# A change to a kernel

A Trainium2 kernel in Tile for eight cores. Each change is traced through the code before it is run; then its result is given, and at the end why.

## The inputs

From the reference program:

~~~python
kernel_name = 'mk_decoder_postln_d1_seqx_r8_1b9ce9'
~~~

The reference program's inputs, by name, type and shape, before any split over the cores:

~~~text
x: bfloat16 [32, 64, 512]
ctx_4096: bfloat16 [32, 64, 512]
mask_BxSxS2_ff1: bfloat16 [32, 64, 64]
L0_attn_Wq: bfloat16 [512, 512]
L0_attn_bq: bfloat16 [512]
L0_attn_Wk: bfloat16 [512, 512]
L0_attn_bk: bfloat16 [512]
L0_attn_Wv: bfloat16 [512, 512]
L0_attn_bv: bfloat16 [512]
L0_attn_Wo: bfloat16 [512, 512]
L0_attn_bo: bfloat16 [512]
L0_xattn_wq: bfloat16 [512, 4096]
L0_xattn_wk: bfloat16 [512, 1024]
L0_xattn_wv: bfloat16 [512, 1024]
L0_xattn_wo: bfloat16 [4096, 512]
L0_ffn_gate_w: bfloat16 [16, 512]
L0_ffn_bias: bfloat16 [16]
L0_ffn_Wg: bfloat16 [16, 256, 512]
L0_ffn_Wu: bfloat16 [16, 256, 512]
L0_ffn_Wd: bfloat16 [16, 512, 256]
L0_ffn_Sg: bfloat16 [256, 512]
L0_ffn_Su: bfloat16 [256, 512]
L0_ffn_Sd: bfloat16 [512, 256]
~~~

## The kernel

This version passes the check below.

~~~python
import math
from contextlib import nullcontext
import numpy as np
import ml_dtypes
import concourse.bass as bass
import concourse.tile as tile
from concourse import mybir
BF = mybir.dt.bfloat16
F32 = mybir.dt.float32
AF = mybir.ActivationFunctionType
ALU = mybir.AluOpType
AX = mybir.AxisListType
ALL = [list(range(8))]
CORES = ("core_a", "core_b", "hbm")
NEG = -1e30
EPS = 1e-5
def input_shard_spec():
    s = (CORES, None, None)
    return {
        "x": s,
        "ctx_4096": s,
        "mask_BxSxS2_ff1": s,
        "L0_ffn_Wg": s,
        "L0_ffn_Wu": s,
        "L0_ffn_Wd": s,
    }
def _tables():
    bf = ml_dtypes.bfloat16
    ident = np.eye(128, dtype=np.float32)
    q = np.arange(128)[:, None] % 64
    k = np.arange(64)[None, :]
    causal = np.where(k <= q, 0.0, NEG).astype(np.float32)
    inv = 1.0 / 10000.0 ** (np.arange(0, 128, 2, dtype=np.float32) / 128)
    ang = inv[:, None].astype(np.float32) * np.arange(64, dtype=np.float32)[None, :]
    cos = np.concatenate([np.cos(ang)] * 2, 0)
    sin = np.concatenate([np.sin(ang)] * 2, 0)
    cb = np.concatenate([ident, causal, cos, -sin, sin], 1).astype(bf)
    par = (np.arange(128) // 16) % 2
    cf = np.concatenate([ident, (par == 0)[:, None], (par == 1)[:, None]], 1).astype(np.float32)
    return cb, cf
def bc(ap, dim, n):
    ap = ap.unsqueeze(dim)
    sh = list(ap.shape)
    sh[dim] = n
    return ap.broadcast_to(sh)
def kernel(tc, ins, outs):
    nc = tc.nc
    ins = {k: v[tuple(slice(None) for _ in v.shape)] for k, v in ins.items()}
    outs = [o[tuple(slice(None) for _ in o.shape)] for o in outs]
    V, S, P, G = nc.vector, nc.scalar, nc.tensor, nc.gpsimd
    cbn, cfn = _tables()
    cb_d = nc.inline_tensor(cbn, "const_bf")
    cf_d = nc.inline_tensor(cfn, "const_f32")
    KB = 1024
    ET = mybir.EngineType
    with (
        tc.sbuf_pool(name="big", bufs=1) as big,
        tc.sbuf_pool(name="cst", bufs=1) as cst,
        tc.sbuf_pool(name="act", bufs=1) as act,
        tc.sbuf_pool(name="wk", bufs=2) as wkp,
        tc.psum_pool(name="ps", bufs=8) as psp,
    ):
        def ps(name="b", dt=F32):
            return psp.tile([128, 512] if dt == F32 else [128, 1024], dt, tag="ps", name=name)
        warm = big.tile([128, 512], BF, offset=96 * KB, name="warm")
        V.memset(warm[:], 1.0)
        wp = ps("warm")
        for _ in range(9):
            P.matmul(wp[:], warm[:, 0:128], warm[:], start=True, stop=True)
        xf = ins["x"].flatten_outer_dims()
        cxf = ins["ctx_4096"].flatten_outer_dims()
        cb = cst.tile([128, 384], BF, name="cb")
        nc.scalar.dma_start(out=cb[:], in_=cb_d[:, :])
        ident = cb[:, 0:128]
        causal = cb[:, 128:192]
        cosT = cb[:, 192:256]
        sinT = cb[:, 256:384].rearrange("p (a k) -> p a k", a=2)
        wT = {}
        for i, nm in enumerate(("q", "k", "v", "o")):
            wT[nm] = big.tile([128, 4, 512], BF, offset=i * 4 * KB, name="wT_" + nm)
        xT = big.tile([128, 4, 256], BF, offset=84 * KB, name="xT")
        cT = big.tile([128, 4, 256], BF, offset=86 * KB, name="cT")
        def tload(dst, src):
            nc.sync.dma_start_transpose(dst, src)
        tload(wT["q"][:], ins["L0_attn_Wq"])
        bqk = cst.tile([128, 128], BF, name="bqk")
        G.memset(bqk[:], 0.0)
        nc.scalar.dma_start(out=bqk[0:4, :], in_=ins["L0_attn_bq"].rearrange("(o p) -> o p", p=128))
        tload(xT[:], xf)
        nc.scalar.dma_start(out=bqk[4:8, :], in_=ins["L0_attn_bk"].rearrange("(o p) -> o p", p=128))
        tload(wT["k"][:], ins["L0_attn_Wk"])
        cf = cst.tile([128, 130], F32, name="cf")
        nc.scalar.dma_start(out=cf[:], in_=cf_d[:, :])
        tload(wT["v"][:], ins["L0_attn_Wv"])
        bvb = cst.tile([128, 512], BF, name="bvb")
        nc.scalar.dma_start(out=bvb[:], in_=ins["L0_attn_bv"].partition_broadcast(128))
        tload(cT[:], cxf)
        wk = big.tile([128, 4, 1024], BF, offset=24 * KB, name="wk")
        nc.sync.dma_start(out=wk[:], in_=ins["L0_xattn_wk"].rearrange("(c p) n -> p c n", p=128))
        tload(wT["o"][:], ins["L0_attn_Wo"])
        wv = big.tile([128, 4, 1024], BF, offset=32 * KB, name="wv")
        nc.sync.dma_start(out=wv[:], in_=ins["L0_xattn_wv"].rearrange("(c p) n -> p c n", p=128))
        mk = act.tile([128, 2, 64], BF, name="mk")
        nc.sync.dma_start(
            out=mk[:], in_=ins["mask_BxSxS2_ff1"].flatten_outer_dims().rearrange("(t p) k -> p t k", p=128)
        )
        xn = big.tile([128, 2, 512], BF, offset=80 * KB, name="xn")
        nc.sync.dma_start(out=xn[:], in_=xf.rearrange("(t p) d -> p t d", p=128))
        bob = cst.tile([128, 512], BF, tag="bob", name="bob")
        nc.sync.dma_start(out=bob[:], in_=ins["L0_attn_bo"].partition_broadcast(128))
        ebb = cst.tile([128, 16], BF, name="ebb")
        nc.sync.dma_start(out=ebb[:], in_=ins["L0_ffn_bias"].partition_broadcast(128))
        wq = []
        wqd = ins["L0_xattn_wq"].rearrange("(c p) n -> p c n", p=128)
        for g, off in enumerate((48, 56, 64, 72)):
            wq.append(big.tile([128, 4, 1024], BF, offset=off * KB, name=f"wq{g}"))
        def load_wq(g):
            nc.sync.dma_start(out=wq[g][:], in_=wqd[:, :, g * 1024:(g + 1) * 1024])
        wod = ins["L0_xattn_wo"].rearrange("(h p) d -> p h d", p=128)
        wos = [big.tile([128, 16, 512], BF, offset=96 * KB, name="wo0"), None]
        def load_wo(i):
            if i:
                wos[1] = big.tile([128, 16, 512], BF, offset=112 * KB, name="wo1")
            nc.sync.dma_start(out=wos[i][:], in_=wod[:, i * 16:(i + 1) * 16, :])
        myT = big.tile([128, 2, 3, 1024], BF, offset=134 * KB, name="myT")
        moe = [None, None]
        shw = big.tile([128, 3, 1024], BF, offset=128 * KB, name="shw")
        def cpv(out, in_):
            nc.any.tensor_copy(out, in_)
        def cps(out, in_):
            nc.any.tensor_copy(out, in_)
        evn = [0]
        def alt(out, in_):
            evn[0] += 1
            (cpv if evn[0] % 2 else cps)(out, in_)
        xres = act.tile([128, 2, 512], F32, name="xres")
        x1 = xres
        x2 = xres
        x1T = act.tile([128, 2, 4, 128], BF, name="x1T")
        x2T = x1T
        mh = cst.tile([128, 1], F32, name="mh")
        bcol = cst.tile([128, 8], F32, name="bcol")
        def ln_stats(src):
            st = wkp.tile([128, 6], F32, tag="st", name="st")
            V.bn_stats(st[:], src)
            mv = wkp.tile([128, 2], F32, tag="mv", name="mv")
            V.bn_aggr(mv[:], st[:])
            ve = wkp.tile([128, 1], F32, tag="ve", name="ve")
            V.tensor_scalar(ve[:], mv[:, 1:2], EPS, None, ALU.add)
            rs = wkp.tile([128, 1], F32, tag="rs", name="rs")
            G.tensor_tensor(rs[:], ve[:], mh[:], ALU.pow)
            return mv, rs
        SA = [dict(), dict()]
        so = lambda t, off: int((112 + 7.5 * t + off) * KB)
        def s_q(t):
            d = SA[t]
            qps = ps("qps")
            P.matmul(qps[:].rearrange("p (o k) -> p o k", o=4), bqk[:], bc(ident[:, 0:4], 2, 128),
                     start=True, stop=False, skip_group_check=True)
            for o in range(4):
                for c in range(4):
                    P.matmul(qps[:, o * 128:(o + 1) * 128], wT["q"][:, c, o * 128:(o + 1) * 128],
                             xT[:, c, t * 128:(t + 1) * 128], start=False, stop=(c == 3), skip_group_check=True)
            d["qT"] = qT = big.tile([128, 4, 128], BF, offset=so(t, 0), name=f"qT{t}")
            S.copy(qT[:], qps[:].rearrange("p (o k) -> p o k", o=4))
        def s_k(t):
            d = SA[t]
            kps = ps("kps")
            P.matmul(kps[:].rearrange("p (o k) -> p o k", o=4), bqk[:], bc(ident[:, 4:8], 2, 128),
                     start=True, stop=False, skip_group_check=True)
            for o in range(4):
                for c in range(4):
                    P.matmul(kps[:, o * 128:(o + 1) * 128], wT["k"][:, c, o * 128:(o + 1) * 128],
                             xT[:, c, t * 128:(t + 1) * 128], start=False, stop=(c == 3), skip_group_check=True)
            d["kEO"] = kEO = big.tile([128, 4, 2, 2, 64], BF, offset=so(t, 2), name=f"kEO{t}")
            for pr in range(2):
                S.activation(kEO[:, :, :, pr, :], kps[:].rearrange("p (o h k) -> p o h k", o=4, h=2), AF.Copy,
                             scale=cf[:, 128 + pr:129 + pr])
        def s_v(t):
            d = SA[t]
            vps = ps("vps")
            for c in range(4):
                P.matmul(vps[:], xT[:, c, t * 128:(t + 1) * 128], wT["v"][:, c, :], start=(c == 0), stop=(c == 3))
            Va = d["Va"] = big.tile([128, 32, 17], BF, offset=so(t, 4), name=f"Va{t}")
            G.memset(Va[:, :, 16:17], 1.0)
            V.tensor_tensor(Va[:, :, 0:16], vps[:].rearrange("p (h d) -> p h d", d=16),
                            bvb[:].rearrange("p (h d) -> p h d", d=16), ALU.add)
        def s_sc(t, mm):
            d = SA[t]
            if mm == 0:
                d["Pm"] = big.tile([128, 4, 8, 64], BF, offset=(40 + 4 * t) * KB, name=f"Pm{t}")
                d["mx"] = wkp.tile([128, 4, 8], F32, tag="mx", name="mx")
            qT, kEO, Pm, mx = d["qT"], d["kEO"], d["Pm"], d["mx"]
            sc = {}
            for m in (2 * mm, 2 * mm + 1):
                sc[m] = ps("sc")
                P.matmul(sc[m][:].rearrange("p (h k) -> p h k", k=64), ident, bc(causal, 1, 8),
                         start=True, stop=False, skip_group_check=True)
            for c in range(4):
                for hb in range(2):
                    for m in sc:
                        P.matmul(sc[m][hb * 64:(hb + 1) * 64, c * 128:(c + 1) * 128],
                                 qT[32 * m:32 * m + 32, c, hb * 64:(hb + 1) * 64],
                                 kEO[32 * m:32 * m + 32, c, hb, :, :].rearrange("p a k -> p (a k)"),
                                 start=False, stop=True, skip_group_check=True)
            for m in sc:
                v = sc[m][:].rearrange("p (h k) -> p h k", k=64)
                V.reduce_max(mx[:, m, :], v, axis=AX.X)
                V.tensor_tensor(Pm[:, m], v, bc(mx[:, m, :], 2, 64), ALU.subtract)
                S.activation(Pm[:, m], Pm[:, m], AF.Exp, scale=0.25)
        def s_tr(t, mm, ev):
            d = SA[t]
            if mm == 0:
                d["PT"] = big.tile([128, 4, 8, 64], BF, offset=(88 + 4 * t) * KB, name=f"PT{t}")
                d["att"] = big.tile([128, 512], BF, offset=so(t, 5.25), name=f"att{t}")
            Pm, PT = d["Pm"], d["PT"]
            pt = ps("pt", BF)
            for i in range(16):
                for hb in range(2):
                    r = slice(hb * 64, hb * 64 + 64)
                    P.transpose(pt[r, i * 64:(i + 1) * 64], Pm[r, mm * 2 + i // 8, i % 8, :], ident[r, hb * 64:hb * 64 + 64])
            ev(PT[:, 2 * mm:2 * mm + 2], pt[:].rearrange("p (m c k) -> p m c k", m=2, c=8))
        def s_pv(t, mm):
            d = SA[t]
            PT, att = d["PT"], d["att"]
            ov = ps("o0")
            for c in range(4):
                for m2 in range(2):
                    for a in range(2):
                        for hb in range(2):
                            r = slice(hb * 64, hb * 64 + 64)
                            m = mm * 2 + m2
                            i = c * 4 + m2 * 2 + a
                            P.matmul(ov[r, i * 17:(i + 1) * 17], PT[r, m, c * 2 + a, :],
                                     d["Va"][r, c * 8 + m * 2 + a, :], start=True, stop=True)
            o = ov[:, 0:272].rearrange("p (c x d) -> p c x d", c=4, x=4)
            rs = wkp.tile([128, 4, 4], F32, tag="rsm", name="rsm")
            V.reciprocal(rs[:], o[:, :, :, 16])
            V.tensor_tensor(att[:].rearrange("p (c n x d) -> p n c x d", c=4, n=2, x=4)[:, mm],
                            o[:, :, :, 0:16], bc(rs[:], 3, 16), ALU.mult)
        def s_at(t):
            d = SA[t]
            aT = d["aT"] = big.tile([128, 4, 128], BF, offset=so(t, 1), name=f"aT{t}")
            pt = ps("pat", BF)
            for c in range(4):
                P.transpose(pt[:, c * 128:(c + 1) * 128], d["att"][:, c * 128:(c + 1) * 128], ident)
            S.copy(aT[:], pt[:, 0:512].rearrange("p (c k) -> p c k", c=4))
        def s_wo(t):
            d = SA[t]
            op = ps("op")
            for c in range(4):
                P.matmul(op[:], d["aT"][:, c, :], wT["o"][:, c, :], start=(c == 0), stop=(c == 3))
            xp = wkp.tile([128, 512], F32, tag="xp", name="xp")
            V.tensor_tensor(xp[:], op[:], xres[:, t, :], ALU.add)
            mv, rs = ln_stats(xp[:])
            d["xb"] = xb = wkp.tile([128, 512], BF, tag="xb", name="xb", bufs=1)
            V.tensor_scalar(xb[:], xp[:], mv[:, 0:1], rs[:], ALU.subtract, ALU.mult)
            V.tensor_scalar(x1[:, t, :], xp[:], mv[:, 0:1], rs[:], ALU.subtract, ALU.mult)
        def s_x1(t):
            pt = ps("pxt", BF)
            for c in range(4):
                P.transpose(pt[:, c * 128:(c + 1) * 128], SA[t]["xb"][:, c * 128:(c + 1) * 128], ident)
            S.copy(x1T[:, t], pt[:, 0:512].rearrange("p (c k) -> p c k", c=4))
        def rope(Aps, Bps, dst):
            ab = wkp.tile([128, 2, 8, 64], BF, tag="ab", name="ab")
            S.copy(ab[:, 0], Aps.rearrange("p (n k) -> p n k", k=64))
            S.copy(ab[:, 1], Bps.rearrange("p (n k) -> p n k", k=64))
            m1 = wkp.tile([128, 2, 8, 64], BF, tag="m1", name="m1", bufs=1)
            m2 = wkp.tile([128, 2, 8, 64], BF, tag="m2", name="m2", bufs=1)
            V.tensor_tensor(m1[:].rearrange("p a n k -> p (a n) k"), ab[:].rearrange("p a n k -> p (a n) k"),
                            bc(cosT, 1, 16), ALU.mult)
            V.tensor_tensor(m2[:], ab[:, ::-1], bc(sinT, 2, 8), ALU.mult)
            V.tensor_tensor(dst, m1[:].rearrange("p a n k -> p a (n k)"), m2[:].rearrange("p a n k -> p a (n k)"), ALU.add)
        kAB = act.tile([128, 2, 2, 4, 128], BF, name="kAB")
        VAs = [big.tile([128, 1024], BF, offset=(150 + 2 * t) * KB, name=f"VA{t}") for t in range(2)]
        mb = act.tile([128, 2, 64], BF, name="mb")
        def c_k(t):
            tok = slice(t * 128, (t + 1) * 128)
            A, B = ps("ka"), ps("kb")
            for half, dst in ((0, A), (1, B)):
                for g in range(4):
                    for c in range(4):
                        for i in range(2):
                            o = g * 256 + i * 128 + half * 64
                            P.matmul(dst[i * 64:(i + 1) * 64, g * 128:(g + 1) * 128], wk[:, c, o:o + 64],
                                     cT[:, c, tok], start=(c == 0), stop=(c == 3))
            rope(A[:], B[:], kAB[:, t].rearrange("p a g k -> p a (g k)"))
        def c_v(t, nh):
            tok = slice(t * 128, (t + 1) * 128)
            vp = ps("vp")
            for c in range(4):
                P.matmul(vp[:], cT[:, c, tok], wv[:, c, nh * 512:(nh + 1) * 512], start=(c == 0), stop=(c == 3))
            S.copy(VAs[t][:, nh * 512:(nh + 1) * 512], vp[:])
        def tl_moe(j, i):
            src = ins["L0_ffn_" + ("Wg", "Wu", "Wd")[i]][j]
            tload(myT[:, j, i].rearrange("p (c r) -> p c r", c=(4, 4, 2)[i]), src)
        def tl_sh(i):
            tload(shw[:, i].rearrange("p (c r) -> p c r", c=(4, 4, 2)[i]), ins["L0_ffn_" + ("Sg", "Su", "Sd")[i]])
        def bcast(j):
            moe[j] = big.tile([128, 8, 3, 1024], BF, offset=48 * j * KB, name=f"moe{j}")
            with tc.collective(replica_groups=ALL, shared_outs=[moe[j][:]], sems=1) as cc:
                src = myT[:, j].rearrange("p a b -> p (a b)")
                dst = moe[j][:].rearrange("p r a b -> p r (a b)")
                cc.remote_dma_broadcast_einops(dst, src, remote_sem=cc.sems[0], repeat="R p f -> S p R f")
                cc.wait_inc(cc.sems[0], 16, acquire=[moe[j][:]])
        gwT = cst.tile([128, 4, 16], F32, name="gwT")
        ebf = cst.tile([128, 16], F32, name="ebf")
        cwbs = [None, None]
        wops = [None, None]
        U = {}
        def x_q(t, g):
            d = U.setdefault((t, g // 2), dict(q=[None, None]))
            A, B = ps("qa"), ps("qb")
            for half, dst in ((0, A), (1, B)):
                for j in range(4):
                    for c in range(4):
                        for i in range(2):
                            o = i * 512 + j * 128 + half * 64
                            P.matmul(dst[i * 64:(i + 1) * 64, j * 128:(j + 1) * 128],
                                     wq[g][:, c, o:o + 64], x1T[:, t, c, :], start=(c == 0), stop=(c == 3))
            q = wkp.tile([128, 2, 4, 128], BF, tag=f"q{g % 2}", name="q")
            rope(A[:], B[:], q[:].rearrange("p a g k -> p a (g k)"))
            d["q"][g % 2] = q
        def x_sc(t, gp):
            d = U[t, gp]
            sc = []
            for rr in range(2):
                s = ps("xsc")
                P.matmul(s[:].rearrange("p (h k) -> p h k", k=64), ident, bc(mb[:, t], 1, 8),
                         start=True, stop=False, skip_group_check=True)
                sc.append(s)
            for g2 in range(2):
                g = gp * 2 + g2
                for j in range(4):
                    for half in range(2):
                        for hb in range(2):
                            for rr in range(2):
                                i = g2 * 4 + j
                                P.matmul(sc[rr][hb * 64:(hb + 1) * 64, i * 64:(i + 1) * 64],
                                         d["q"][g2][rr * 64:(rr + 1) * 64, half, j, hb * 64:(hb + 1) * 64],
                                         kAB[rr * 64:(rr + 1) * 64, t, half, g, hb * 64:(hb + 1) * 64],
                                         start=False, stop=(half == 1), skip_group_check=True)
            d["Pm"] = Pm = wkp.tile([128, 2, 8, 64], BF, tag="xPm", name="xPm")
            mx = wkp.tile([128, 2, 8], BF, tag="xmx", name="xmx")
            sm = wkp.tile([128, 2, 8], F32, tag="xsm", name="xsm")
            rc = wkp.tile([128, 2, 8], F32, tag="xrc", name="xrc")
            for rr in range(2):
                v = sc[rr][:].rearrange("p (h k) -> p h k", k=64)
                V.tensor_reduce(mx[:, rr, :], v, axis=AX.X, op=ALU.max, negate=True)
                P.matmul(v, ident, bc(mx[:, rr, :], 2, 64), start=False, stop=True, skip_group_check=True)
                S.activation(Pm[:, rr], v, AF.Exp, scale=1.0 / math.sqrt(128.0))
            for rr in range(2):
                V.reduce_sum(sm[:, rr, :], Pm[:, rr], axis=AX.X)
                V.reciprocal(rc[:, rr, :], sm[:, rr, :])
                G.tensor_tensor(Pm[:, rr], Pm[:, rr], bc(rc[:, rr, :], 2, 64), ALU.mult)
        def x_tr(t, gp):
            d = U[t, gp]
            d["PT"] = PT = wkp.tile([128, 2, 8, 64], BF, tag="xPT", name="xPT")
            pt = ps("xpt", BF)
            for rr in range(2):
                for i in range(8):
                    for hb in range(2):
                        r = slice(hb * 64, hb * 64 + 64)
                        P.transpose(pt[r, (rr * 8 + i) * 64:(rr * 8 + i + 1) * 64], d["Pm"][r, rr, i, :],
                                    ident[r, hb * 64:hb * 64 + 64])
            for rr in range(2):
                (cpv if rr else cps)(PT[:, rr], pt[:, rr * 512:(rr + 1) * 512].rearrange("p (i k) -> p i k", i=8))
        def x_pv(t, g):
            d = U[t, g // 2]
            PT = d["PT"]
            oT = wkp.tile([128, 2, 4, 2, 64], BF, tag="oT", name="oT")
            ov = [ps("xo0"), ps("xo1")]
            for rr in range(2):
                kv = 2 * g + rr
                for hb in range(2):
                    r = slice(hb * 64, hb * 64 + 64)
                    P.matmul(ov[hb][:, rr * 256:(rr + 1) * 256].rearrange("p (j k) -> p j k", j=4),
                             VAs[t][r, kv * 128:(kv + 1) * 128], PT[r, rr, (g % 2) * 4:(g % 2) * 4 + 4, :],
                             start=True, stop=True)
            for hb in range(2):
                (cpv if hb else cps)(oT[:, :, :, hb, :], ov[hb][:].rearrange("p (r j k) -> p r j k", r=2, j=4))
            d["oT", g % 2] = oT
        def x_wo(t, g):
            d = U[t, g // 2]
            if g == 0:
                wops[t] = psp.tile([128, 512], F32, tag="ps", name="wop")
            for rr in range(2):
                for j in range(4):
                    h = (2 * g + rr) * 4 + j
                    P.matmul(wops[t][:], d["oT", g % 2][:, rr, j].rearrange("p a k -> p (a k)"),
                             wos[h // 16][:, h % 16, :], start=(h == 0), stop=(h == 31))
        R = [dict(), dict()]
        def x_ln(t):
            xp = wkp.tile([128, 512], F32, tag="xp", name="xp2")
            V.tensor_tensor(xp[:], wops[t][:], x1[:, t, :], ALU.add)
            mv, rs = ln_stats(xp[:])
            V.tensor_scalar(x2[:, t, :], xp[:], mv[:, 0:1], rs[:], ALU.subtract, ALU.mult)
        def x_t2(t):
            pt = ps("p2t")
            for c in range(4):
                P.transpose(pt[:, c * 128:(c + 1) * 128], x2[:, t, c * 128:(c + 1) * 128], cf[:, 0:128])
            x2f = R[t]["x2f"] = wkp.tile([128, 4, 128], F32, tag="xp", name="x2f")
            S.copy(x2f[:], pt[:].rearrange("p (c k) -> p c k", c=4))
            V.tensor_copy(x2T[:, t], pt[:].rearrange("p (c k) -> p c k", c=4))
        def r_gate(t):
            lp = ps("lp")
            for c in range(4):
                P.matmul(lp[:, 0:16], R[t]["x2f"][:, c, :], gwT[:, c, :], start=(c == 0), stop=(c == 3))
            th = wkp.tile([128, 16], F32, tag="th", name="th")
            S.activation(th[:], lp[:, 0:16], AF.Tanh, scale=0.5)
            sg = wkp.tile([128, 16], F32, tag="sgm", name="sgm")
            V.tensor_scalar(sg[:], th[:], 0.5, 0.5, ALU.mult, ALU.add)
            V.tensor_tensor(sg[:], sg[:], ebf[:], ALU.add)
            m8 = wkp.tile([128, 8], F32, tag="m8", name="m8")
            V.max(m8[:], sg[:])
            s4 = wkp.tile([128, 1], F32, tag="s4", name="s4")
            V.reduce_sum(s4[:], m8[:, 0:4], axis=AX.X)
            V.tensor_scalar(s4[:], s4[:], 1e-20, None, ALU.add)
            r4 = wkp.tile([128, 1], F32, tag="r4", name="r4")
            V.reciprocal(r4[:], s4[:])
            ind = wkp.tile([128, 16], BF, tag="ind", name="ind")
            V.tensor_scalar(ind[:], sg[:], m8[:, 3:4], None, ALU.is_ge)
            cw = wkp.tile([128, 16], F32, tag="cw", name="cw")
            V.tensor_tensor(cw[:], ind[:], sg[:], ALU.mult)
            P.matmul(lp[0:1, 16:32], one[:], ind[:], start=True, stop=True)
            fl = wkp.tile([1, 16], mybir.dt.int32, tag="fl", name="fl")
            V.tensor_copy(fl[:], lp[0:1, 16:32])
            R[t]["fl"] = fl
            cwh = R[t]["cwh"] = wkp.tile([128, 16], BF, tag="cwh", name="cwh")
            V.tensor_scalar(cwh[:], cw[:], r4[:], 0.5, ALU.mult, ALU.mult)
        def r_regs(t):
            _, R[t]["n"] = nc.values_load_multi_w_load_instructions(R[t]["fl"][0:1, 0:16], engines=[ET.PE])
        def r_cwb(t):
            cwb = cwbs[t] = big.tile([128, 16, 128], BF, offset=(146 + 4 * t) * KB, name=f"cwb{t}")
            for q in range(4):
                cp = ps("cwp")
                for e in range(4):
                    ee = q * 4 + e
                    P.matmul(cp[:, e * 128:(e + 1) * 128], R[t]["cwh"][:, ee:ee + 1].broadcast_to([128, 128]), ident,
                             start=True, stop=True)
                alt(cwb[:, q * 4:(q + 1) * 4, :], cp[:].rearrange("p (e k) -> p e k", e=4))
        accs = [None, None]
        Z = []
        gup = []
        NG = 3
        def when(cond):
            return nullcontext() if cond is None else tc.If(cond > 0)
        def e_gu(t, w, e, n, cond):
            wg = w[:, 0].rearrange("p (c r) -> p c r", c=4)
            wu = w[:, 1].rearrange("p (c r) -> p c r", c=4)
            if len(gup) < NG:
                gup.append(ps(f"gu{len(gup)}"))
            gu = gup[n % NG]
            with when(cond):
                for mat, ww in ((0, wg), (1, wu)):
                    for i in range(2):
                        o = mat * 256 + i * 128
                        for c in range(4):
                            P.matmul(gu[:, o:o + 128], ww[:, c, i * 128:(i + 1) * 128], x2T[:, t, c, :],
                                     start=(c == 0), stop=(c == 3))
            gv = gu[:, 0:256].rearrange("p (i k) -> p i k", i=2)
            uv = gu[:, 256:512].rearrange("p (i k) -> p i k", i=2)
            sg = wkp.tile([128, 2, 128], BF, tag="sg", name="sg", bufs=3)
            S.activation(sg[:], gv, AF.Tanh, scale=0.5)
            V.scalar_tensor_tensor(sg[:], sg[:], 1.0, gv, ALU.add, ALU.mult)
            if e is not None:
                z = wkp.tile([128, 2, 128], BF, tag="z", name="z", bufs=4)
                G.tensor_tensor(sg[:], sg[:], bc(cwbs[t][:, e, :], 1, 2), ALU.mult)
                V.tensor_tensor(z[:], uv, sg[:], ALU.mult)
            else:
                z = wkp.tile([128, 2, 128], BF, tag="zsh", name="zsh", bufs=2)
                V.scalar_tensor_tensor(z[:], sg[:], 0.5, uv, ALU.mult, ALU.mult)
            return z
        def e_dn(t, w, z, parts, cond, start=False, stop=False):
            wd = w[:, 2].rearrange("p (c r) -> p c r", c=2)
            with when(cond):
                for i in parts:
                    P.matmul(accs[t][:], z[:, i, :], wd[:, i, :], start=start, stop=stop, skip_group_check=True)
        of = outs[0].flatten_outer_dims().rearrange("(r t p) d -> t p r d", r=8, t=2)
        FN = [dict(), dict()]
        def f_ln(t):
            xp = FN[t]["xp"] = wkp.tile([128, 512], F32, tag="xp", name="xp3")
            V.tensor_tensor(xp[:], accs[t][:], x2[:, t, :], ALU.add)
            FN[t]["mv"], FN[t]["rs"] = ln_stats(xp[:])
        def f_y(t):
            yb = FN[t]["yb"] = wkp.tile([128, 512], BF, tag="xb", name="yb", bufs=1)
            V.tensor_scalar(yb[:], FN[t]["xp"][:], FN[t]["mv"][:, 0:1], FN[t]["rs"][:], ALU.subtract, ALU.mult)
        def f_send(t):
            every = big.tile([128, 8, 512], BF, offset=(96 + 8 * t) * KB, name=f"every{t}")
            with tc.collective(replica_groups=ALL, shared_outs=[every[:]], sems=1) as cc:
                cc.remote_dma_broadcast_einops(every[:], FN[t]["yb"][:], remote_sem=cc.sems[0], repeat="R p f -> S p R f")
                cc.wait_inc(cc.sems[0], 16, acquire=[every[:]])
            nc.sync.dma_start(out=of[t], in_=every[:])
        G.memset(mh[:], -0.5)
        one = cst.tile([128, 1], BF, name="one")
        G.memset(one[:], 1.0)
        load_wq(0)
        tl_moe(0, 0)
        load_wq(1)
        tl_moe(0, 1)
        tl_moe(0, 2)
        load_wq(2)
        tl_moe(1, 0)
        tl_moe(1, 1)
        load_wq(3)
        tl_moe(1, 2)
        tl_sh(0)
        load_wo(0)
        tl_sh(1)
        tl_sh(2)
        gw = cst.tile([16, 512], BF, tag="bob", name="gw")
        guard = big.tile([128, 2], BF, offset=16 * KB, name="guard")
        for t in range(2):
            G.tensor_tensor(xres[:, t, :], xn[:, t, :], bob[:], ALU.add)
        nc.sync.dma_start(out=gw[:], in_=ins["L0_ffn_gate_w"][:, :])
        G.tensor_tensor(guard[:], shw[:, 2, 0:2], myT[:, 1, 2, 0:2], ALU.add)
        s_q(0)
        s_k(0)
        s_sc(0, 0)
        s_v(0)
        s_sc(0, 1)
        s_q(1)
        s_k(1)
        V.tensor_scalar(mb[:], mk[:], 0.0, NEG, ALU.is_equal, ALU.mult)
        s_tr(0, 0, cps)
        c_k(0)
        s_tr(0, 1, cps)
        s_sc(1, 0)
        s_pv(0, 0)
        s_v(1)
        s_pv(0, 1)
        s_sc(1, 1)
        c_v(0, 0)
        s_at(0)
        c_v(0, 1)
        s_wo(0)
        c_k(1)
        s_tr(1, 0, cps)
        s_x1(0)
        s_tr(1, 1, cps)
        x_q(0, 0)
        s_pv(1, 0)
        s_pv(1, 1)
        x_q(0, 1)
        s_at(1)
        x_sc(0, 0)
        s_wo(1)
        x_q(0, 2)
        load_wo(1)
        x_q(0, 3)
        c_v(1, 0)
        x_tr(0, 0)
        c_v(1, 1)
        x_sc(0, 1)
        x_pv(0, 0)
        s_x1(1)
        x_pv(0, 1)
        bcast(0)
        x_wo(0, 0)
        x_q(1, 0)
        x_wo(0, 1)
        x_tr(0, 1)
        x_q(1, 1)
        x_pv(0, 2)
        x_pv(0, 3)
        x_sc(1, 0)
        x_wo(0, 2)
        x_wo(0, 3)
        x_ln(0)
        x_q(1, 2)
        x_tr(1, 0)
        pg = ps("pg", BF)
        for c in range(4):
            P.transpose(pg[:, c * 16:(c + 1) * 16], gw[:, c * 128:(c + 1) * 128], cb[0:16, 0:16])
        S.copy(gwT[:], pg[:, 0:64].rearrange("p (c e) -> p c e", c=4))
        S.copy(ebf[:], ebb[:])
        x_t2(0)
        x_q(1, 3)
        bcast(1)
        r_gate(0)
        x_pv(1, 0)
        x_sc(1, 1)
        x_pv(1, 1)
        x_wo(1, 0)
        r_cwb(0)
        x_wo(1, 1)
        seq = [(j, r) for j in range(2) for r in range(8)]
        items = []
        for t in range(2):
            items.append((t, None, None))
            items += [(t, j, r) for j, r in seq]
        C0 = 7
        LAG = 2
        zq = {}
        extra = {}
        def at(n, f, *a):
            extra.setdefault(n, []).append((f, a))
        def dn(n):
            t, j, r = items[n]
            if j is None:
                accs[t] = psp.tile([128, 512], F32, tag="ps", name=f"macc{t}")
                e_dn(t, shw, zq[n], [0], None, start=True)
                return
            cond = None if n < C0 else R[t]["n"][2 * r + j]
            e_dn(t, moe[j][:, r], zq.pop(n), [0, 1], cond)
            if n % 17 == 16:
                e_dn(t, shw, zq.pop(17 * t), [1], None, stop=True)
        at(2, x_tr, 1, 1)
        at(3, x_pv, 1, 2)
        at(4, x_pv, 1, 3)
        at(5, x_wo, 1, 2)
        at(5, x_wo, 1, 3)
        at(5, x_ln, 1)
        at(5, r_regs, 0)
        at(8, x_t2, 1)
        at(9, r_gate, 1)
        at(11, r_cwb, 1)
        at(16, r_regs, 1)
        at(19, f_ln, 0)
        at(21, f_y, 0)
        at(23, f_send, 0)
        for n, (t, j, r) in enumerate(items):
            w = shw if j is None else moe[j][:, r]
            e = None if j is None else 2 * r + j
            cond = None if (e is None or n < C0) else R[t]["n"][e]
            zq[n] = e_gu(t, w, e, n, cond)
            if n >= LAG:
                dn(n - LAG)
            for f, a in extra.get(n, []):
                f(*a)
        for n in range(34 - LAG, 34):
            dn(n)
        f_ln(1)
        f_y(1)
        f_send(1)
~~~

## The check

Each version is built for the chip and then run in the instruction-level simulator with its race detector on. The run must end, and the outputs must be finite and agree with the reference within bounds. A version can fail by a data race, a semaphore race, a deadlock, NaN or inf, wrong values, a read of memory that it has not written, or a refusal by the build. The simulator fills memory that was never written with NaN and refuses most reads of bytes that still belong to an earlier tile. Tile gives a tile its slot at its first write; tiles of one tag take their slots in the order in which the code first writes them, while other ready work may be reordered; a deadlock over slots is found when the kernel is built.

## Change 1, to the kernel above

~~~diff
--- before.py
+++ after.py
@@ -442,15 +442,18 @@
         accs = [None, None]
         Z = []
         gup = []
-        NG = 3
+        C0 = 7
+        NG, NB = 5, 9
+        sgs, zs = [], []
         def when(cond):
             return nullcontext() if cond is None else tc.If(cond > 0)
         def e_gu(t, w, e, n, cond):
             wg = w[:, 0].rearrange("p (c r) -> p c r", c=4)
             wu = w[:, 1].rearrange("p (c r) -> p c r", c=4)
-            if len(gup) < NG:
-                gup.append(ps(f"gu{len(gup)}"))
-            gu = gup[n % NG]
+            k = n % 3 if n < NB else (n - NB) % NG
+            if k >= len(gup):
+                gup.append(ps(f"gu{k}"))
+            gu = gup[k]
             with when(cond):
                 for mat, ww in ((0, wg), (1, wu)):
                     for i in range(2):
@@ -460,16 +463,29 @@
                                      start=(c == 0), stop=(c == 3))
             gv = gu[:, 0:256].rearrange("p (i k) -> p i k", i=2)
             uv = gu[:, 256:512].rearrange("p (i k) -> p i k", i=2)
-            sg = wkp.tile([128, 2, 128], BF, tag="sg", name="sg", bufs=3)
+            if n < C0:
+                sg = wkp.tile([128, 2, 128], BF, tag="sg", name="sg", bufs=3)
+            else:
+                if len(sgs) < 4:
+                    sgs.append(big.tile([128, 2, 128], BF, offset=134 * KB + 512 * len(sgs), name="sgr"))
+                sg = sgs[(n - C0) % 4]
             S.activation(sg[:], gv, AF.Tanh, scale=0.5)
             V.scalar_tensor_tensor(sg[:], sg[:], 1.0, gv, ALU.add, ALU.mult)
             if e is not None:
-                z = wkp.tile([128, 2, 128], BF, tag="z", name="z", bufs=4)
                 G.tensor_tensor(sg[:], sg[:], bc(cwbs[t][:, e, :], 1, 2), ALU.mult)
-                V.tensor_tensor(z[:], uv, sg[:], ALU.mult)
-            else:
+            return sg, uv
+        def e_z(n, e, sg, uv):
+            if e is None:
                 z = wkp.tile([128, 2, 128], BF, tag="zsh", name="zsh", bufs=2)
                 V.scalar_tensor_tensor(z[:], sg[:], 0.5, uv, ALU.mult, ALU.mult)
+                return z
+            if n < C0:
+                z = wkp.tile([128, 2, 128], BF, tag="z", name="z", bufs=4)
+            else:
+                if len(zs) < 6:
+                    zs.append(big.tile([128, 2, 128], BF, offset=138 * KB + 512 * len(zs), name="zr"))
+                z = zs[(n - C0) % 6]
+            V.tensor_tensor(z[:], uv, sg[:], ALU.mult)
             return z
         def e_dn(t, w, z, parts, cond, start=False, stop=False):
             wd = w[:, 2].rearrange("p (c r) -> p c r", c=2)
@@ -589,9 +605,9 @@
         for t in range(2):
             items.append((t, None, None))
             items += [(t, j, r) for j, r in seq]
-        C0 = 7
-        LAG = 2
+        LAG, LZ = 4, 1
         zq = {}
+        sq = {}
         extra = {}
         def at(n, f, *a):
             extra.setdefault(n, []).append((f, a))
@@ -616,18 +632,21 @@
         at(9, r_gate, 1)
         at(11, r_cwb, 1)
         at(16, r_regs, 1)
-        at(19, f_ln, 0)
-        at(21, f_y, 0)
-        at(23, f_send, 0)
+        at(21, f_ln, 0)
+        at(23, f_y, 0)
+        at(25, f_send, 0)
         for n, (t, j, r) in enumerate(items):
             w = shw if j is None else moe[j][:, r]
             e = None if j is None else 2 * r + j
             cond = None if (e is None or n < C0) else R[t]["n"][e]
-            zq[n] = e_gu(t, w, e, n, cond)
+            sq[n] = (n, e) + e_gu(t, w, e, n, cond)
+            if n >= LZ:
+                zq[n - LZ] = e_z(*sq.pop(n - LZ))
             if n >= LAG:
                 dn(n - LAG)
             for f, a in extra.get(n, []):
                 f(*a)
+        zq[33] = e_z(*sq.pop(33))
         for n in range(34 - LAG, 34):
             dn(n)
         f_ln(1)
~~~

### Trace

1. Hunks in order.
- `NG = 3` becomes `C0 = 7`, `NG, NB = 5, 9`, and lists `sgs, zs` are added. `gup` grows from three to five PSUM tiles of tag "ps".
- The gu index becomes `k = n % 3 if n < NB else (n - NB) % NG`, with a tile made when `k >= len(gup)`.
- From n = 7, `sg` comes from a four-tile ring at 134 KB and `z` from a six-tile ring at 138 KB. Before that the wkp tags "sg" (3), "z" (4) and "zsh" (2) still serve.
- The `z` step moves to `e_z`, run one item later. LAG goes from 2 to 4.
- `f_ln(0)`, `f_y(0)` and `f_send(0)` move from 19, 21, 23 to 21, 23, 25. A tail `e_z` is added for item 33.

2. Gu index by hand. n = 0, 1, 2 make gu0, gu1, gu2; n = 3..8 reuse k = 0,1,2,0,1,2. n = 9, 10, 11 give k = 0, 1, 2, last used by items 6, 7, 8. n = 12 gives k = 3 and n = 13 gives k = 4, so gu3 and gu4 are created there. n = 17 gives 3, n = 18 gives 4, n = 33 gives 24 % 5 = 4. `len(gup)` is 3 at n = 12 and 4 at n = 13, so each append lands at its index.

3. Does a rewrite of a gu tile meet the delayed reader? Item 6 is read by `e_z` in iteration 7, and gu0 is rewritten at n = 9. Item 8 is read in iteration 9 and gu2 is rewritten at n = 11. Every reuse in code order follows the read by at least one iteration, and the WAR dependency is on the same tile, so it is tracked.

4. PSUM slots: eight. In iteration 3: gu0-2, `wops[1]` and two `ov` tiles, six. In iteration 4 `accs[0]` joins, first written by `dn(0)`, so `x_pv(1, 3)` makes seven. `wops[1]` ends with `x_ln(1)` at 5. At 11, gu0-2 and `accs[0]` leave four for `cwp`. From 13: five gu plus `accs[0]`, six. `dn(17)` in iteration 21 writes `accs[1]` before `f_ln(0)` reads `accs[0]`, so seven. No more than eight is needed, and each freed tile has its readers earlier in the code.

5. Is `accs[0]` complete for `f_ln(0)`? `dn(16)` runs in iteration 20 and issues the closing shared part `[1]` with `stop=True`; `f_ln(0)` is at 21. The order holds.

6. z bookkeeping. Iteration 1 writes `zq[0]`, and `dn(0)` comes in iteration 4. Tag "z": iteration 5 writes z for item 4 while items 1, 2, 3 are live, four tiles for four bufs, and `dn(1)` follows. Iteration 6 needs the slot of item 1, whose last reader is already traced. "zsh" item 0 lives to `dn(16)` and item 17 takes the second buf at iteration 18. `zq[33]` is set before the closing loop `dn(30..33)`.

7. The rings. `zs` is appended for n = 7..12 as indices 0..5; n = 17 takes "zsh", which only leaves index 4 unused on that round. z of item n is written at n+1 and read at n+4; its slot returns at n+7. `sgs` is appended for n = 7..10; sg of item n is last read at n+1 and rewritten by n+4. Both sequences are ordered by tracked tile accesses.

8. Bytes under the rings. `myT` is 2·3·1024·2 = 12 KiB at 134..146 KB. `sgr` takes 134..136 KB and `zr` 138..141 KB, all inside it. The readers of `myT` are `guard`, `bcast(0)` and `bcast(1)`, traced before the item loop, so the overlapping tiles wait on those releases. `bcast(1)` needs `wq` readers up to `x_q(1, 3)`, also earlier, so the wait closes no cycle. `cwb0` starts at 146 KB, untouched.

9. Operand rules. `G.tensor_tensor` still touches only `sg` and `cwbs`, in SBUF. `V.tensor_tensor(z[:], uv, sg[:], ...)` has one PSUM input. Registers for t = 0 are loaded at 5 and first tested at 7; those for t = 1 are loaded at 16 and tested at 18.

10. Who writes gu3 before its first read? At n = 12 the item is (0, 1, 3), e = 7, and `cond = None if (e is None or n < C0) else R[t]["n"][e]` is a register. The only writes of gu3 lie in `with when(cond):`, which is `tc.If(cond > 0)`. Outside it, `S.activation(sg[:], gv, AF.Tanh, scale=0.5)` reads gu3 always, and `e_z` reads `uv`. n = 13 does the same for gu4 with e = 9.

11. Did the three-tile ring have this shape? No: gu0-2 were first written at n = 0, 1, 2, where `n < C0` makes `cond` None and the matmuls unconditional. A later skipped If left the tile's own finite old data, multiplied by a zero `cwb`. gu3 and gu4 have no such write until n = 17 and n = 18.

12. What does a skipped If leave? The count is `one` times `ind`, the tokens of this core's tile that pick expert e. When it is 0, gu3's bank holds what an earlier "ps" tile left, such as `cwp` or `lp`, and the read of `gv` touches bytes of an earlier tile, which the simulator refuses. The zero `cwb` does not help, since the refusal is at the read.

13. Is a zero count reached? Four of sixteen experts for 128 tokens averages 32 each, so a balanced gate would never skip. `ebb` biases the choice, however, and eight cores each test experts 7 and 9 at n = 12 and 13. The Ifs earn their cost only when some counts are zero, which suggests skewed routing. The drawn values are not printed, so this remains likely rather than proven.

14. Weighing. The slot count, the rings over `myT`, the lag and the moved tail all close. The one open place is the first write of gu3 and gu4 under a runtime condition with an unconditional reader. The forecast is that some core has no token for expert 7 or 9 in its first tile, and the ScalarE read at n = 12 or 13 is refused as another tile's data. A balanced routing would let it pass.

Verdict before the run: it reads memory that it has not written, or goes out of bounds (chance of passing: 35 in 100).

### Result

The version read memory that it had not written, or went out of bounds.

~~~text
concourse.bass_interp.WorkerFailure: Worker process crashed during simulation: 1 (exit code 1), 2 (exit code 1), 3 (exit code 1), 4 (exit code 1), 6 (exit code 1), 7 (exit code 1), 8 (exit code 1)
Worker 1 raised RuntimeError: Attempt to read data for psum tensor gu3_2616 (id: 101) accessed memory that's potentially conflicting with
- cwp_2592 (line 64, id: 97)
(The other workers' errors are in this exception's `raised`, and on stderr.)
~~~

## Trying a fix

Steps 10 to 12 found it. Worker 1 refuses a read of gu3_2616 (id 101) over bytes of cwp_2592 (line 64, id 97): item 12's If was likely skipped. gu4 has the same shape at item 13. Each needs an unconditional first write, supplied where the tile is created.

~~~diff
--- before.py
+++ after.py
@@ -454,4 +454,6 @@
             if k >= len(gup):
                 gup.append(ps(f"gu{k}"))
+                if cond is not None:
+                    V.memset(gup[k][:], 0.0)
             gu = gup[k]
             with when(cond):
~~~

The memset covers all 512 fp32 columns of gu3 and gu4 outside the If, so an arm skipped at item 12 or 13 leaves zeros, which give a zero z. A taken arm overwrites them with start=True. The slot count stays at most seven, and the tiles keep their place in the order of first writes. What remains is a fault hidden behind the early stop: the rings over myT, which the remote sends read, or the later reuse of slots. Both looked ordered, so passing is likely. Chance of passing: 87 in 100.

The patched version passed the check.

The pass confirms the patched lines together; it was not run on a chip. The memset cures the undefined read and gives up no part of the change, at the price of one VectorE write for each late tile. The only failure printed named `gu3`, so the need at `gu4` rests on the code. The forecast's "at most seven" is too low: at n = 11, `gu0` to `gu2`, `accs[0]` and four `cwp` tiles can fill all eight slots.

## Why change 1 failed

The deciding rule comes from the check: most reads of bytes that still belong to an earlier tile are refused, even where the value read is never used. In the kernel before the change, `gup[n % NG]` held three tiles, all first written at n = 0, 1, 2, where `cond` is None.

On a chip the result would likely be unharmed (not run). The stale values go through a zero `cwbs` column, and `e_dn` for that item is skipped by the same register, so `z` is never used. The memset supplies defined bytes and changes no value that reaches the output.

The trace in hindsight. The forecast of the change was right, by the real cause. Steps 10 and 12 decided it: a first write under a runtime condition, an unconditional reader, and the old tile named as a candidate.

Step 11 is right about the three-tile ring but false in the second half of "until n = 17 and n = 18". Item 17 is the shared expert and writes `gu3` unconditionally. Item 18 is (1, 0, 0), whose `cond` is `R[1]["n"][0]`, and items 23, 28 and 33 are conditional as well, so `gu4` never got an unconditional write before the patch.

Step 13 rested on a guess about routing that is not printed. The refused read bears it out for item 12 on worker 1; the printed text does not say which tile failed on the other workers.

The patched version ran to its end and agreed with the reference, which is consistent with the recounts of gu indices, PSUM slots, z buffers and `myT` bytes.

To carry over. A tile that is read outside an If needs a write that every path makes before that read. When a ring of reused tiles is enlarged past the point where its writes become conditional, check this for each new tile.
